# A change to a kernel

A Trainium2 kernel in raw Bass. Each change is traced through the code before it is run; then its result is given, and at the end why.

## The inputs

From the reference program:

~~~python
kernel_name = 'mk_adj_preln_d2_adj_r2_2f3a7f'
~~~

The reference program's inputs, by name, type and shape:

~~~text
x: float32 [4096, 128]
adj: float32 [4096, 4096]
L0_gnn_weight: float32 [128, 128]
L0_gnn_bias: float32 [128]
L1_gnn_weight: float32 [256, 128]
L1_gnn_bias: float32 [128]
~~~

## The kernel

This version passes the check below. Parts that the changes do not touch are left out, as marked.

~~~python
from contextlib import ExitStack
import numpy as np
import concourse.bass as bass
from concourse import mybir
F32 = mybir.dt.float32
F32R = mybir.dt.float32r
I32 = mybir.dt.int32
ACT = mybir.ActivationFunctionType
ALU = mybir.AluOpType
AX_X = mybir.AxisListType.X
P = 128
N = 4096
D = 128
TILES = N // P
BLOCK = 1024
BLOCKS = N // BLOCK
BT = BLOCK // P
PAIRS = TILES // 2
BANK = 512
HALVES = BLOCK // BANK
UNIT = 2 * BLOCK
SLOTS = 8
HI_BUFS, LO_BUFS = 4, 4
LAYER_UNITS = BLOCKS * PAIRS
LN_EPS = 1e-5
MIN_NORM = 1e-15
BALL = float(np.float32(1.0 - 1e-5))
ATANH_CLIP = float(np.float32(1.0 - 1e-7))
ATANH_BALL = float(0.5 * (np.log1p(np.float64(np.float32(BALL))) - np.log1p(-np.float64(np.float32(BALL)))))
SERIES_BELOW = 0.3
SERIES = [1.0 / (2 * k + 1) for k in range(1, 8)]
KEPT_ORDER = [8, 9, 10, 11, 0, 1, 2, 3, 4, 5, 6, 7, 12, 13, 14, 15]
PLAIN_ORDER = list(range(PAIRS))
KEPT_LOADS = list(range(0, 8))
W0T, W0, W1_SELF, W1_AGG, EYE, CENTER, CONSTS = range(7)
def two_layers(nc, x, x_t, adj_units, consts, bias0, bias1, out):
    with ExitStack() as ctx:
        def sb(name, shape, dt=F32):
            return ctx.enter_context(nc.sbuf_tensor(name, shape, dt))
        def sem(name):
            return ctx.enter_context(nc.semaphore(name))
        ring = sb("ring", [P, SLOTS, UNIT])
        adj_hi = sb("adj_hi", [P, HI_BUFS, UNIT], F32R)
        adj_lo = sb("adj_lo", [P, LO_BUFS, UNIT], F32R)
        x_rows = sb("x_rows", [P, TILES, D])
        h_rows = sb("h_rows", [P, TILES, D])
        feat_hi = sb("feat_hi", [P, TILES, D], F32R)
        feat_lo = sb("feat_lo", [P, TILES, D], F32R)
        tmp_a = sb("tmp_a", [P, BT, D])
        tmp_b = sb("tmp_b", [P, BT, D])
        tmp_c = sb("tmp_c", [P, BT, D])
        cst = sb("cst", [P, CONSTS, D])
        b0_col = sb("b0_col", [P, 1])
        b0_row = sb("b0_row", [P, D])
        b1_row = sb("b1_row", [P, D])
        ones = sb("ones", [P, P])
        b0_sq = sb("b0_sq", [P, 1])
        v_col = sb("v_col", [P, 1])
        bs = sb("bs", [P, 8])
        bn6 = sb("bn6", [P, TILES, 6])
        mv = sb("mv", [P, TILES, 2])
        S = 40
        sc = sb("sc", [P, S, TILES])
        root_tmp = sb("root_tmp", [P, 3, TILES])
        ps_ = sb("ps_", [P, 16, BT])
        half_b = sb("half_b", [P, 2, BT])
        mhalf_b = sb("mhalf_b", [P, BT])
        psum = ctx.enter_context(nc.psum_tensor("psum", [P, 8, BANK], F32))
        turned = psum[:, 4:6, :].rearrange("p a b -> p (a b)")
        prod = psum[:, 6:8, :].rearrange("p a b -> p (a b)")
        const_loaded = sem("const_loaded")
        xt_loaded = [sem(f"xt_loaded{c}") for c in range(BLOCKS)]
        x_loaded = sem("x_loaded")
        slot_loaded = [sem(f"slot_loaded{s}") for s in range(SLOTS)]
        made = sem("made")
        setup_v = sem("setup_v")
# ... lines 77 to 80 left out
        relued = sem("relued")
        squared = sem("squared")
        projected = sem("projected")
        kept = sem("kept")
        reduced = sem("reduced")
        row_v = sem("row_v")
        row_a = sem("row_a")
        tangent = sem("tangent")
        feat_hi_ready = sem("feat_hi_ready")
        feat_lo_ready = sem("feat_lo_ready")
        hi_ready = sem("hi_ready")
        lo_ready = sem("lo_ready")
        unit_done = sem("unit_done")
# ... lines 94 to 101 left out
        stored = sem("stored")
        ident = cst[:, EYE, :]
        def ring_pair(slot):
            return ring[:, slot, :]
        xt_sb = ring[:, 6:8, :].rearrange("p a b -> p (a b)")
        ut = [ring[:, 5, i * BLOCK:(i + 1) * BLOCK] for i in range(2)]
        ut_sq = [ring[:, 4, i * BLOCK:(i + 1) * BLOCK] for i in range(2)]
        mx_sq = [tmp_a, tmp_b]
        cen = psum[:, 0:2, :].rearrange("p a b -> p (a b)")
        u_norm2 = psum[:, 2, 0:TILES]
        mx_dot_b = psum[:, 3, 0:TILES]
        setup_ps = psum[:, 0, 0:2]
        block = ctx.enter_context(nc.Block())
        @block.sync
        def _(sp):
            sp.dma_start(cst[:, :, :], consts).then_inc(const_loaded, 16)
            sp.dma_start(b0_col[:, :], bias0.rearrange("(d a) -> d a", a=1)).then_inc(const_loaded, 16)
            sp.dma_start(b0_row[:, :], bias0.rearrange("(a d) -> a d", a=1).broadcast_to([P, D])).then_inc(const_loaded, 16)
            sp.dma_start(b1_row[:, :], bias1.rearrange("(a d) -> a d", a=1).broadcast_to([P, D])).then_inc(const_loaded, 16)
            for c in range(BLOCKS):
                sp.dma_start(xt_sb[:, c * BLOCK:(c + 1) * BLOCK], x_t[:, c * BLOCK:(c + 1) * BLOCK]).then_inc(xt_loaded[c], 16)
            sp.dma_start(x_rows[:, :, :], x.rearrange("(t p) d -> p t d", p=P)).then_inc(x_loaded, 16)
            def load(slot, unit):
                sp.dma_start(ring_pair(slot), adj_units[unit]).then_inc(slot_loaded[slot], 16)
            for u in range(4):
                load(u, u)
            sp.wait_ge(projected, BLOCKS)
            for u in range(4, SLOTS):
                load(u, u)
            for u in range(SLOTS, PAIRS):
                sp.wait_ge(lo_ready, u - SLOTS + 1)
                load(u % SLOTS, u)
            with sp.Fori(1, BLOCKS) as b:
                for u in range(PAIRS):
                    sp.wait_ge(lo_ready, b * PAIRS + (u - SLOTS + 1))
                    load(u % SLOTS, b * PAIRS + u)
            for k in KEPT_LOADS:
                sp.wait_ge(lo_ready, LAYER_UNITS + k % 4 + 1 + 4 * (k // 4))
                load(k % 4, (BLOCKS - 1) * PAIRS + k)
            with sp.Fori(1, BLOCKS) as b:
                for u in range(PAIRS):
                    sp.wait_ge(lo_ready, b * PAIRS + (LAYER_UNITS + u - SLOTS + 1))
                    load(u % SLOTS, b * (-PAIRS) + ((BLOCKS - 1) * PAIRS + u))
        @block.gpsimd
        def _(pool):
            nc.gpsimd.memset(ones[:, :], 1.0).then_inc(made, 1)
            nc.gpsimd.memset(half_b[:, :, :], 0.5).then_inc(made, 1)
            nc.gpsimd.memset(mhalf_b[:, :], -0.5).then_inc(made, 1)
            pool.wait_ge(made, 3)
            pool.wait_ge(setup_v, 3)
            nc.gpsimd.tensor_tensor(bs[:, 1:2], bs[:, 0:1], half_b[:, 0, 0:1], ALU.pow).then_inc(setup_g, 1)
            with pool.Fori(1, BLOCKS + 1) as b:
                pool.wait_ge(post_v, (b - 1) * POST_V + POSTV["sums"])
                nc.gpsimd.tensor_tensor(ps_[:, 2:4, :], ps_[:, 0:2, :], half_b[:, :, :], ALU.pow).then_inc(post_g, 1)
                pool.wait_ge(post_v, (b - 1) * POST_V + POSTV["var"])
                nc.gpsimd.tensor_tensor(ps_[:, 12, :], ps_[:, 11, :], mhalf_b[:, :], ALU.pow).then_inc(post_g, 1)
        @block.tensor
        def _(pe):
            pe.wait_ge(const_loaded, 64)
            pe.wait_ge(made, 3)
            pe.wait_ge(setup_v, 1)
            nc.tensor.matmul(setup_ps[:, 0:1], cst[:, W0, :], b0_col[:, :], start=True, stop=True)
            nc.tensor.matmul(setup_ps[:, 1:2], ones[:, :], b0_sq[:, :], start=True, stop=True).then_inc(setup_p, 1)
            pe.wait_ge(setup_v, 3)
            def center(c):
                pe.wait_ge(xt_loaded[c], 16)
                if c:
                    pe.wait_ge(relued, c)
                for h in range(HALVES):
                    q = slice(h * BANK, (h + 1) * BANK)
                    mm = nc.tensor.matmul(cen[:, q], cst[:, CENTER, :], xt_sb[:, c * BLOCK + h * BANK:c * BLOCK + (h + 1) * BANK],
                                          start=True, stop=True)
                mm.then_inc(centered, 1)
            def project(c):
                mx = turned if c % 2 == 0 else prod
                pe.wait_ge(relued, c + 1)
                if c >= 2:
                    pe.wait_ge(kept, 2 * (c - 1))
                for t in range(BT):
                    ut_t = ut[c % 2][:, t * P:(t + 1) * P]
                    nc.tensor.matmul(mx[:, t * D:(t + 1) * D], ut_t, cst[:, W0T, :], start=True, stop=True)
                    n = c * BT + t
                    nc.tensor.matmul(mx_dot_b[:, n:n + 1], ut_t, v_col[:, :], start=True, stop=True)
                pe.wait_ge(squared, c + 1)
                for t in range(BT):
                    n = c * BT + t
                    mm = nc.tensor.matmul(u_norm2[:, n:n + 1], ut_sq[c % 2][:, t * P:(t + 1) * P], ones[:, 0:1], start=True, stop=True)
                mm.then_inc(projected, 1)
            center(0)
            for c in range(BLOCKS):
                if c + 1 < BLOCKS:
                    center(c + 1)
                project(c)
            def multiply(n0, b, order, feat_waits, hooks):
                acc0 = (b % 2) * HALVES
                for u, k in enumerate(order):
                    if u in hooks:
                        hooks[u]()
                    if k in feat_waits:
                        pe.wait_ge(feat_hi_ready, feat_waits[k])
                        pe.wait_ge(feat_lo_ready, feat_waits[k])
                    hb, lb = u % HI_BUFS, u % LO_BUFS
                    for part, ready, buf in (("hi", hi_ready, adj_hi[:, hb, :]), ("lo", lo_ready, adj_lo[:, lb, :])):
                        pe.wait_ge(ready, n0 + u + 1)
                        for e in range(2):
                            for w in ((feat_hi, feat_lo) if part == "hi" else (feat_hi,)):
                                for h in range(HALVES):
                                    mm = nc.tensor.matmul(psum[:, acc0 + h, :], w[:, 2 * k + e, :],
                                                          buf[:, e * BLOCK + h * BANK:e * BLOCK + (h + 1) * BANK],
                                                          start=(u == 0 and part == "hi" and e == 0 and w is feat_hi),
                                                          stop=(u == PAIRS - 1 and part == "lo" and e == 1))
                    mm.then_inc(unit_done, 1)
            def turn(src, waits):
                for s, v in waits:
                    pe.wait_ge(s, v)
                for t in range(BT):
                    mm = nc.tensor.transpose(turned[:, t * P:(t + 1) * P], src[:, t, :], ident)
                mm.then_inc(turn_done, 1)
            pe.wait_ge(kept, 2 * BLOCKS)
            pe.wait_ge(row_v, ROW["sums"])
            multiply(0, 0, PLAIN_ORDER, {0: 1, 4: 2, 8: 3, 12: 4}, {})
            with pe.Fori(1, BLOCKS) as b:
                multiply(b * PAIRS, b, PLAIN_ORDER, {}, {
                    1: lambda: turn(tmp_a, [(acc_read, b)])})
            multiply(LAYER_UNITS, 0, KEPT_ORDER, {8: BLOCKS + 1, 0: BLOCKS + 2, 4: BLOCKS + 3, 12: BLOCKS + 4}, {
                1: lambda: turn(tmp_a, [(acc_read, BLOCKS)])})
            def last_products(n):
                pe.wait_ge(last_a, 2 * n)
                for t in range(BT):
                    nc.tensor.matmul(prod[:, t * D:(t + 1) * D], tmp_b[:, t, :], cst[:, W1_SELF, :], start=True, stop=False)
                    mm = nc.tensor.matmul(prod[:, t * D:(t + 1) * D], tmp_a[:, t, :], cst[:, W1_AGG, :], start=False, stop=True)
                mm.then_inc(last_p, 1)
            with pe.Fori(1, BLOCKS) as b:
                multiply(b * PAIRS + LAYER_UNITS, b, PLAIN_ORDER, {}, {
                    1: lambda: turn(tmp_c, [(last_v, (b - 1) * LAST_V + LASTV["h"])]),
                    3: lambda: last_products(b)})
            turn(tmp_c, [(last_v, (BLOCKS - 1) * LAST_V + LASTV["h"])])
            last_products(BLOCKS)
        @block.scalar
        def _(act):
            act.wait_ge(setup_v, 4)
            nc.scalar.activation(bs[:, 3:4], bs[:, 2:3], ACT.Tanh).then_inc(setup_a, 1)
            for c in range(BLOCKS + 1):
                if c < BLOCKS:
                    act.wait_ge(centered, c + 1)
                    if c >= 2:
                        act.wait_ge(projected, c - 1)
                    nc.scalar.activation(ut[c % 2], cen, ACT.Relu).then_inc(relued, 1)
                    act.wait_ge(relued, c + 1)
                    nc.scalar.activation(ut_sq[c % 2], ut[c % 2], ACT.Square).then_inc(squared, 1)
                if c:
                    k = c - 1
                    mx = turned if k % 2 == 0 else prod
                    act.wait_ge(projected, k + 1)
                    nc.scalar.activation(h_rows[:, k * BT:(k + 1) * BT, :].rearrange("p t d -> p (t d)"), mx, ACT.Copy).then_inc(kept, 1)
                    if k >= 2:
                        act.wait_ge(reduced, k - 1)
                    nc.scalar.activation(mx_sq[k % 2][:, :, :].rearrange("p t d -> p (t d)"), mx, ACT.Square).then_inc(kept, 1)
            act.wait_ge(row_v, ROW["ln1_in"])
            nc.scalar.activation(sc[:, 9, :], sc[:, 8, :], ACT.Ln).then_inc(row_a, 1)
            act.wait_ge(row_v, ROW["tanh_in"])
            nc.scalar.activation(sc[:, 11, :], sc[:, 10, :], ACT.Tanh).then_inc(row_a, 1)
            act.wait_ge(row_v, ROW["ln2_in"])
            nc.scalar.activation(sc[:, 13, :], sc[:, 12, :], ACT.Ln).then_inc(row_a, 1)
            def split_hi(n, u, slot, loads, first=False):
                if loads is not None:
                    act.wait_ge(slot_loaded[slot], loads * 16)
                if not first:
                    act.wait_ge(unit_done, n - HI_BUFS + 1)
                nc.scalar.activation(adj_hi[:, u % HI_BUFS, :], ring_pair(slot), ACT.Copy).then_inc(hi_ready, 1)
            def copy_acc(count_before, dst, b):
                act.wait_ge(unit_done, count_before)
                acc = psum[:, ((b - 1) % 2) * HALVES:((b - 1) % 2) * HALVES + HALVES, :] if isinstance(b, int) else \
                    psum[:, bass.ds(((b + 1) % 2) * HALVES, HALVES), :]
                return nc.scalar.activation(dst[:, :, :].rearrange("p t d -> p (t d)"), acc.rearrange("p a b -> p (a b)"), ACT.Copy)
            for u, k in enumerate(PLAIN_ORDER):
                if u % 4 == 0:
                    c = u // 4
                    rows = slice(c * BT, (c + 1) * BT)
                    act.wait_ge(tangent, c + 1)
                    nc.scalar.activation(feat_hi[:, rows, :], h_rows[:, rows, :], ACT.Copy).then_inc(feat_hi_ready, 1)
                split_hi(u, u, u % SLOTS, u // SLOTS + 1, first=u < HI_BUFS)
            nc.scalar.activation(bs[:, 7:8], bs[:, 2:3], ACT.Tanh).then_inc(setup_a, 1)
            def post(b, step):
                base = (b - 1) * POST_A
                if step == 0:
                    i = copy_acc(b * PAIRS, tmp_a, b)
                    i.then_inc(acc_read, 1)
                elif step == 1:
                    act.wait_ge(turn_done, b)
                    nc.scalar.activation(tmp_b[:, :, :].rearrange("p t d -> p (t d)"), turned, ACT.Square).then_inc(post_a, 1)
                elif step == 2:
                    nc.scalar.activation(tmp_c[:, :, :].rearrange("p t d -> p (t d)"), turned, ACT.Relu).then_inc(post_a, 1)
                elif step == 3:
                    act.wait_ge(post_a, base + 2)
                    nc.scalar.activation(tmp_a[:, :, :].rearrange("p t d -> p (t d)"),
                                         tmp_c[:, :, :].rearrange("p t d -> p (t d)"), ACT.Square).then_inc(post_a, 1)
                elif step == 4:
                    act.wait_ge(post_v, (b - 1) * POST_V + POSTV["tanh_in"])
                    nc.scalar.activation(ps_[:, 8, :], ps_[:, 7, :], ACT.Tanh).then_inc(post_a, 1)
            POST_AT = {3: [0], 5: [1], 6: [2, 3], 11: [4]}
            with act.Fori(1, BLOCKS) as b:
                for u in range(PAIRS):
                    for step in POST_AT.get(u, []):
                        post(b, step)
                    split_hi(b * PAIRS + u, u, u % SLOTS, b * 2 + (u // SLOTS + 1))
            def feat_split(c, count):
                rows = slice(c * BT, (c + 1) * BT)
                nc.scalar.activation(feat_hi[:, rows, :], h_rows[:, rows, :], ACT.Relu).then_inc(feat_hi_ready, 1)
            PRE = 2 * BLOCKS
            for u, k in enumerate(KEPT_ORDER):
                n = LAYER_UNITS + u
                if u == 0:
                    act.wait_ge(unit_done, LAYER_UNITS - 4)
                    act.wait_ge(post_v, (BLOCKS - 2) * POST_V + POSTV["h"])
                    feat_split(2, 1)
                if u == 1:
# ... lines 319 to 326 left out
                if u == 13:
                    act.wait_ge(post_v, (BLOCKS - 1) * POST_V + POSTV["h"])
                    feat_split(3, 4)
            def last(b, step):
                if step == 0:
                    copy_acc(b * PAIRS + LAYER_UNITS, tmp_a, b).then_inc(last_a, 1)
                elif step == 1:
                    act.wait_ge(turn_done, b + BLOCKS)
                    nc.scalar.activation(tmp_b[:, :, :].rearrange("p t d -> p (t d)"), turned, ACT.Copy).then_inc(last_a, 1)
                else:
                    act.wait_ge(last_v, (b - 1) * LAST_V + LASTV["y"])
                    act.dma_start(out_blocks[b * -1 + BLOCKS], tmp_c[:, :, :]).then_inc(stored, 16)
            out_blocks = out.rearrange("(g t p) d -> g p t d", p=P, t=BT)
            LAST_AT = {3: 0, 5: 1, 11: 2}
# ... lines 341 to 347 left out
            for step in range(3):
                last(BLOCKS, step)
            act.wait_ge(stored, 16 * BLOCKS)
        @block.vector
        def _(dve):
            V = nc.vector
            def steps(s, names):
                state = {"n": 0}
                def done(ins, name=None):
                    ins.then_inc(s, 1)
                    state["n"] += 1
                    if name:
                        assert names[name] == state["n"], (name, state["n"])
                    return state["n"]
                return done
            dve.wait_ge(const_loaded, 64)
            V.tensor_tensor(b0_sq[:, :], b0_col[:, :], b0_col[:, :], ALU.mult).then_inc(setup_v, 1)
            dve.wait_ge(setup_p, 1)
            V.tensor_copy(v_col[:, :], setup_ps[:, 0:1]).then_inc(setup_v, 1)
            V.tensor_copy(bs[:, 0:1], setup_ps[:, 1:2]).then_inc(setup_v, 1)
            dve.wait_ge(setup_g, 1)
            V.tensor_scalar(bs[:, 2:3], bs[:, 1:2], MIN_NORM, None, ALU.max).then_inc(setup_v, 1)
            dve.wait_ge(setup_a, 1)
            V.tensor_scalar(bs[:, 4:5], bs[:, 3:4], BALL, None, ALU.min).then_inc(setup_v, 1)
            dve.wait_ge(setup_v, 5)
            V.reciprocal(bs[:, 5:6], bs[:, 2:3]).then_inc(setup_v, 1)
            V.tensor_tensor(bs[:, 6:7], bs[:, 4:5], bs[:, 4:5], ALU.mult).then_inc(setup_v, 1)
            dve.wait_ge(setup_v, 6)
            V.tensor_tensor(bs[:, 0:1], bs[:, 4:5], bs[:, 5:6], ALU.mult).then_inc(setup_v, 1)
            cb, y2 = bs[:, 0:1], bs[:, 6:7]
            dve.wait_ge(setup_v, 8)
            done = steps(row_v, ROW)
            dve.wait_ge(x_loaded, 16)
            for t in range(TILES):
                i = V.bn_stats(bn6[:, t, :], x_rows[:, t, :])
            done(i, "bn")
            dve.wait_ge(row_v, ROW["bn"])
            for t in range(TILES):
                i = V.bn_aggr(mv[:, t, :], bn6[:, t, :])
            done(i, "aggr")
            for c in range(BLOCKS):
                dve.wait_ge(kept, 2 * (c + 1))
                V.tensor_reduce(sc[:, 2, c * BT:(c + 1) * BT], mx_sq[c % 2][:, :, :], AX_X, ALU.add).then_inc(reduced, 1)
            dve.wait_ge(row_v, ROW["aggr"])
            V.tensor_scalar(sc[:, 0, :], mv[:, :, 1], LN_EPS, None, ALU.add)
            dve.wait_ge(projected, BLOCKS)
            V.tensor_copy(sc[:, 1, :], u_norm2)
            MB = sc[:, 14, :]
            dve.wait_ge(reduced, BLOCKS)
            done(V.tensor_copy(MB, mx_dot_b), "sums")
            def r(i):
                return sc[:, i, :]
            def need(n):
                dve.wait_ge(row_v, n)
            def artanh(w, ratio, t, ln_name, ln_out, ln_count):
                done(V.tensor_scalar(r(t), r(w), -1.0, 1.0, ALU.mult, ALU.add))
                n = done(V.tensor_tensor(r(t + 3), r(w), r(w), ALU.mult))
                need(n)
# ... lines 406 to 441 left out
            RSTD, UN, MN_ = r(3), r(4), r(5)
# ... lines 443 to 454 left out
            done(V.tensor_tensor(r(10), r(22), r(27), ALU.mult), "tanh_in")
# ... lines 456 to 461 left out
            PN = r(30)
# ... lines 463 to 492 left out
            done(V.tensor_scalar(r(6), r(21), 0.0, None, ALU.max), "zn2")
# ... lines 494 to 499 left out
            n = done(V.reciprocal(r(20), r(39)))
            artanh(19, 12, 23, "ln2_in", 13, 3)
            n = done(V.tensor_tensor(r(21), r(27), r(20), ALU.mult))
            need(n)
            done(V.tensor_tensor(r(22), r(21), r(33), ALU.mult))
            n = done(V.tensor_tensor(r(35), r(21), r(34), ALU.mult))
            need(n)
            done(V.tensor_tensor(r(36), r(22), r(32), ALU.mult))
            n = done(V.tensor_scalar(r(37), r(35), cb, None, ALU.mult))
            need(n)
            def split_lo(n, u, slot, first=False):
                dve.wait_ge(hi_ready, n + 1)
                if not first:
                    dve.wait_ge(unit_done, n - LO_BUFS + 1)
                V.tensor_tensor(adj_lo[:, u % LO_BUFS, :], ring_pair(slot), adj_hi[:, u % HI_BUFS, :].bitcast(F32),
                                ALU.subtract).then_inc(lo_ready, 1)
            bias_part = [tmp_a, tmp_b]
            def tangent_of(c):
                rows = slice(c * BT, (c + 1) * BT)
                V.tensor_tensor(bias_part[c % 2][:, :, :], b0_row[:, None, :].broadcast_to([P, BT, D]),
                                r(37)[:, rows, None].broadcast_to([P, BT, D]), ALU.mult).then_inc(row_v, 1)
                need(ROW_END + c + 1)
                for t in range(BT):
                    j = c * BT + t
                    i = V.scalar_tensor_tensor(out=h_rows[:, j, :], in0=h_rows[:, j, :], scalar=sc[:, 36, j:j + 1],
                                               in1=bias_part[c % 2][:, t, :], op0=ALU.mult, op1=ALU.add)
                i.then_inc(tangent, 1)
            def tangent_lo(c):
                rows = slice(c * BT, (c + 1) * BT)
                dve.wait_ge(feat_hi_ready, c + 1)
                V.tensor_tensor(feat_lo[:, rows, :], h_rows[:, rows, :], feat_hi[:, rows, :].bitcast(F32),
                                ALU.subtract).then_inc(feat_lo_ready, 1)
            ROW_END = n
            assert ROW_END == ROW["end"], ROW_END
            tangent_of(0)
            tangent_lo(0)
            for u in range(PAIRS):
                split_lo(u, u, u % SLOTS, first=u < LO_BUFS)
                if u % 4 == 0 and u // 4 + 1 < BLOCKS:
                    tangent_of(u // 4 + 1)
                if u % 4 == 3 and u // 4 + 1 < BLOCKS:
                    tangent_lo(u // 4 + 1)
            def post(b, step):
                v0, a0, g0 = (b - 1) * POST_V, (b - 1) * POST_A, (b - 1) * 2
                t0 = (b - 1) * BT
                q = lambda i: ps_[:, i, :]
                def did(ins, name):
                    ins.then_inc(post_v, 1)
                if step == 0:
                    dve.wait_ge(post_a, a0 + 1)
                    did(V.tensor_reduce(q(0), tmp_b[:, :, :], AX_X, ALU.add), "s2")
                elif step == 1:
                    dve.wait_ge(post_a, a0 + 3)
                    did(V.tensor_reduce(q(1), tmp_a[:, :, :], AX_X, ALU.add), "sums")
                elif step == 2:
                    dve.wait_ge(post_g, g0 + 1)
                    did(V.tensor_scalar(q(4), q(2), MIN_NORM, None, ALU.max), "un")
                    did(V.tensor_scalar(q(5), q(2), ATANH_BALL, None, ALU.min), "clipped")
                    dve.wait_ge(post_v, v0 + 4)
                    did(V.reciprocal(q(6), q(4)), "run")
                    dve.wait_ge(post_v, v0 + 5)
                    did(V.tensor_tensor(q(9), q(5), q(6), ALU.mult), "c1")
                    dve.wait_ge(post_v, v0 + 6)
                    did(V.tensor_tensor(q(10), q(9), q(3), ALU.mult), "rn0")
                    dve.wait_ge(post_v, v0 + 7)
                    did(V.tensor_scalar(q(7), q(10), MIN_NORM, None, ALU.max), "tanh_in")
                elif step == 3:
                    dve.wait_ge(post_v, v0 + 8)
                    did(V.reciprocal(q(13), q(7)), "rrn")
                    dve.wait_ge(post_v, v0 + 9)
                    did(V.tensor_tensor(q(14), q(13), q(9), ALU.mult), "c2")
                    dve.wait_ge(post_v, v0 + 10)
                    dve.wait_ge(post_a, a0 + 4)
                    did(V.scalar_tensor_tensor(out=q(15), in0=q(8), scalar=BALL, in1=q(14), op0=ALU.min, op1=ALU.mult), "c")
                    dve.wait_ge(post_v, v0 + 11)
                    for t in range(BT):
                        i = V.scalar_tensor_tensor(out=x_rows[:, t0 + t, :], in0=tmp_c[:, t, :], scalar=ps_[:, 15, t:t + 1],
                                                   in1=x_rows[:, t0 + t, :], op0=ALU.mult, op1=ALU.add)
                    did(i, "x1")
                elif step == 4:
                    for t in range(BT):
                        i = V.bn_stats(bn6[:, t, :], x_rows[:, t0 + t, :])
                    did(i, "bn")
                elif step == 5:
                    for t in range(BT):
                        i = V.bn_aggr(mv[:, t, :], bn6[:, t, :])
                    did(i, "aggr")
                    dve.wait_ge(post_v, v0 + 14)
                    did(V.tensor_scalar(q(11), mv[:, 0:BT, 1], LN_EPS, None, ALU.add), "var")
                elif step == 6:
                    dve.wait_ge(post_g, g0 + 2)
                    for t in range(BT):
                        i = V.tensor_scalar(h_rows[:, t0 + t, :], x_rows[:, t0 + t, :], mv[:, t, 0:1], ps_[:, 12, t:t + 1],
                                            ALU.subtract, ALU.mult)
                    did(i, "h")
            def before_post(b, step):
                if step in (4, 5):
                    dve.wait_ge(post_v, (b - 1) * POST_V + {4: 12, 5: 13}[step])
            POST_AT = {5: 0, 6: 1, 8: 2, 11: 3, 12: 4, 13: 5, 15: 6}
            with dve.Fori(1, BLOCKS) as b:
                for u in range(PAIRS):
                    before_post(b, POST_AT.get(u))
                    split_lo(b * PAIRS + u, u, u % SLOTS)
                    if u in POST_AT:
                        post(b, POST_AT[u])
            def feat_split(c, count):
                rows = slice(c * BT, (c + 1) * BT)
                dve.wait_ge(feat_hi_ready, BLOCKS + count)
                V.scalar_tensor_tensor(out=feat_lo[:, rows, :].rearrange("p t d -> p (t d)"),
                                       in0=h_rows[:, rows, :].rearrange("p t d -> p (t d)"), scalar=0.0,
                                       in1=feat_hi[:, rows, :].bitcast(F32).rearrange("p t d -> p (t d)"),
                                       op0=ALU.max, op1=ALU.subtract).then_inc(feat_lo_ready, 1)
            for u, k in enumerate(KEPT_ORDER):
                if u == 0:
                    feat_split(2, 1)
# ... lines 615 to 625 left out
            def last(b, step):
                v0 = (b - 1) * LAST_V
                rows = bass.ds(b * -BT + TILES, BT) if not isinstance(b, int) else slice(TILES - b * BT, TILES - b * BT + BT)
                if step == 0:
                    V.tensor_scalar(tmp_c[:, :, :], h_rows[:, rows, :], 0.0, None, ALU.max).then_inc(last_v, 1)
                else:
                    dve.wait_ge(last_p, b)
                    V.tensor_tensor(tmp_c[:, :, :], prod.rearrange("p (t d) -> p t d", d=D),
                                    b1_row[:, None, :].broadcast_to([P, BT, D]), ALU.add).then_inc(last_v, 1)
                    dve.wait_ge(last_v, v0 + 2)
                    V.scalar_tensor_tensor(out=tmp_c[:, :, :].rearrange("p t d -> p (t d)"),
                                           in0=tmp_c[:, :, :].rearrange("p t d -> p (t d)"), scalar=0.0,
                                           in1=x_rows[:, rows, :].rearrange("p t d -> p (t d)"),
                                           op0=ALU.max, op1=ALU.add).then_inc(last_v, 1)
            with dve.Fori(1, BLOCKS) as b:
                for u in range(PAIRS):
                    split_lo(b * PAIRS + (LAYER_UNITS + u), u, u % SLOTS)
                    if u == 0:
                        last(b, 0)
                    if u == 8:
                        last(b, 1)
                dve.wait_ge(stored, b * 16)
            last(BLOCKS, 0)
            last(BLOCKS, 1)
ROW = {"bn": 1, "aggr": 2, "sums": 3, "roots": 15, "ln1_in": 27, "tanh_in": 40, "zn2": 64, "zn": 76, "ln2_in": 83, "end": 100}
POSTV = {"sums": 2, "tanh_in": 8, "var": 15, "h": 16}
POST_V, POST_A = 16, 4
LASTV = {"h": 1, "y": 3}
LAST_V = 3
KEPT_POST_AT = {5: 0, 6: 1, 8: 2, 9: 3, 10: 4, 11: 5, 12: 6}
def kernel(x, adj, L0_gnn_weight, L0_gnn_bias, L1_gnn_weight, L1_gnn_bias):
    import concourse.bacc as bacc
    from concourse.bass_utils import run_bass_kernel_spmd
    x, adj, w0, w1 = (np.ascontiguousarray(a) for a in (x, adj, L0_gnn_weight, L1_gnn_weight))
    units = adj.reshape(BLOCKS, BLOCK, PAIRS, 2, P).transpose(0, 2, 4, 3, 1)
    units = np.ascontiguousarray(units).reshape(LAYER_UNITS, P, UNIT)
    eye = np.eye(D, dtype=np.float32)
    center = eye - np.float32(1.0 / D)
    consts = np.ascontiguousarray(np.stack([w0.T, w0, w1[:D], w1[D:], eye, center], axis=1))
    arrays = {
        "x": x, "x_t": np.ascontiguousarray(x.T), "adj_units": units, "consts": consts,
        "bias0": np.ascontiguousarray(L0_gnn_bias), "bias1": np.ascontiguousarray(L1_gnn_bias),
    }
    nc = bacc.Bacc("TRN2", target_bir_lowering=False, num_devices=1, dynamic_dma_scratch_size=1024)
    args = [nc.dram_tensor(k, a.shape, mybir.dt.from_np(a.dtype), kind="ExternalInput").ap() for k, a in arrays.items()]
    args.append(nc.dram_tensor("out", (N, D), F32, kind="ExternalOutput").ap())
    two_layers(nc, *args)
    got = run_bass_kernel_spmd(nc, [arrays], core_ids=[0])
    return got.results[0]["out"]
~~~

## The check

Each version is built for the chip and then run in the instruction-level simulator with its race detector on. The run must end, and the outputs must be finite and agree with the reference within bounds. A version can fail by a data race, a semaphore race, a deadlock, NaN or inf, wrong values, a read of memory that it has not written, or a refusal by the build. The simulator fills memory that was never written with NaN and refuses most reads of bytes that still belong to an earlier tile.

## Change 1, to the kernel above

~~~diff
--- before.py
+++ after.py
@@ -27,8 +27,8 @@
 BALL = float(np.float32(1.0 - 1e-5))
 ATANH_CLIP = float(np.float32(1.0 - 1e-7))
 ATANH_BALL = float(0.5 * (np.log1p(np.float64(np.float32(BALL))) - np.log1p(-np.float64(np.float32(BALL)))))
-SERIES_BELOW = 0.3
-SERIES = [1.0 / (2 * k + 1) for k in range(1, 8)]
+SERIES_BELOW = 0.2
+SERIES = [1.0 / (2 * k + 1) for k in range(1, 6)]
 KEPT_ORDER = [8, 9, 10, 11, 0, 1, 2, 3, 4, 5, 6, 7, 12, 13, 14, 15]
 PLAIN_ORDER = list(range(PAIRS))
 KEPT_LOADS = list(range(0, 8))
@@ -55,7 +55,7 @@
         b1_row = sb("b1_row", [P, D])
         ones = sb("ones", [P, P])
         b0_sq = sb("b0_sq", [P, 1])
-        v_col = sb("v_col", [P, 1])
+        w0t_v = sb("w0t_v", [P, D + 1])
         bs = sb("bs", [P, 8])
         bn6 = sb("bn6", [P, TILES, 6])
         mv = sb("mv", [P, TILES, 2])
@@ -107,9 +107,9 @@
         ut = [ring[:, 5, i * BLOCK:(i + 1) * BLOCK] for i in range(2)]
         ut_sq = [ring[:, 4, i * BLOCK:(i + 1) * BLOCK] for i in range(2)]
         mx_sq = [tmp_a, tmp_b]
-        cen = psum[:, 0:2, :].rearrange("p a b -> p (a b)")
-        u_norm2 = psum[:, 2, 0:TILES]
-        mx_dot_b = psum[:, 3, 0:TILES]
+        cen = [psum[:, 2 * i:2 * i + 2, :].rearrange("p a b -> p (a b)") for i in range(2)]
+        mx_all = psum[:, 4:8, :].rearrange("p a (i c) -> p (a i) c", c=2 * D)
+        mx = mx_all[:, :, 0:D]
         setup_ps = psum[:, 0, 0:2]
         block = ctx.enter_context(nc.Block())
         @block.sync
@@ -165,27 +165,25 @@
             pe.wait_ge(setup_v, 3)
             def center(c):
                 pe.wait_ge(xt_loaded[c], 16)
-                if c:
-                    pe.wait_ge(relued, c)
+                if c >= 2:
+                    pe.wait_ge(relued, c - 1)
                 for h in range(HALVES):
                     q = slice(h * BANK, (h + 1) * BANK)
-                    mm = nc.tensor.matmul(cen[:, q], cst[:, CENTER, :], xt_sb[:, c * BLOCK + h * BANK:c * BLOCK + (h + 1) * BANK],
+                    mm = nc.tensor.matmul(cen[c % 2][:, q], cst[:, CENTER, :], xt_sb[:, c * BLOCK + h * BANK:c * BLOCK + (h + 1) * BANK],
                                           start=True, stop=True)
                 mm.then_inc(centered, 1)
             def project(c):
-                mx = turned if c % 2 == 0 else prod
                 pe.wait_ge(relued, c + 1)
-                if c >= 2:
-                    pe.wait_ge(kept, 2 * (c - 1))
+                if c == 0:
+                    pe.wait_ge(setup_v, 3)
+                else:
+                    pe.wait_ge(kept, 2 * c)
+                    pe.wait_ge(reduced, 2 * c - 1)
                 for t in range(BT):
-                    ut_t = ut[c % 2][:, t * P:(t + 1) * P]
-                    nc.tensor.matmul(mx[:, t * D:(t + 1) * D], ut_t, cst[:, W0T, :], start=True, stop=True)
-                    n = c * BT + t
-                    nc.tensor.matmul(mx_dot_b[:, n:n + 1], ut_t, v_col[:, :], start=True, stop=True)
+                    nc.tensor.matmul(mx_all[:, t, 0:D + 1], ut[c % 2][:, t * P:(t + 1) * P], w0t_v[:, :], start=True, stop=True)
                 pe.wait_ge(squared, c + 1)
                 for t in range(BT):
-                    n = c * BT + t
-                    mm = nc.tensor.matmul(u_norm2[:, n:n + 1], ut_sq[c % 2][:, t * P:(t + 1) * P], ones[:, 0:1], start=True, stop=True)
+                    mm = nc.tensor.matmul(mx_all[:, t, D + 1:D + 2], ut_sq[c % 2][:, t * P:(t + 1) * P], ones[:, 0:1], start=True, stop=True)
                 mm.then_inc(projected, 1)
             center(0)
             for c in range(BLOCKS):
@@ -218,12 +216,12 @@
                     mm = nc.tensor.transpose(turned[:, t * P:(t + 1) * P], src[:, t, :], ident)
                 mm.then_inc(turn_done, 1)
             pe.wait_ge(kept, 2 * BLOCKS)
-            pe.wait_ge(row_v, ROW["sums"])
-            multiply(0, 0, PLAIN_ORDER, {0: 1, 4: 2, 8: 3, 12: 4}, {})
+            pe.wait_ge(reduced, 2 * BLOCKS)
+            multiply(0, 0, PLAIN_ORDER, {g // 2: i + 1 for i, g in enumerate(GROUPS[:-1])}, {})
             with pe.Fori(1, BLOCKS) as b:
                 multiply(b * PAIRS, b, PLAIN_ORDER, {}, {
                     1: lambda: turn(tmp_a, [(acc_read, b)])})
-            multiply(LAYER_UNITS, 0, KEPT_ORDER, {8: BLOCKS + 1, 0: BLOCKS + 2, 4: BLOCKS + 3, 12: BLOCKS + 4}, {
+            multiply(LAYER_UNITS, 0, KEPT_ORDER, {8: NG + 1, 0: NG + 2, 4: NG + 3, 12: NG + 4}, {
                 1: lambda: turn(tmp_a, [(acc_read, BLOCKS)])})
             def last_products(n):
                 pe.wait_ge(last_a, 2 * n)
@@ -239,6 +237,12 @@
             last_products(BLOCKS)
         @block.scalar
         def _(act):
+            def split_hi(n, u, slot, loads, first=False):
+                if loads is not None:
+                    act.wait_ge(slot_loaded[slot], loads * 16)
+                if not first:
+                    act.wait_ge(unit_done, n - HI_BUFS + 1)
+                nc.scalar.activation(adj_hi[:, u % HI_BUFS, :], ring_pair(slot), ACT.Copy).then_inc(hi_ready, 1)
             act.wait_ge(setup_v, 4)
             nc.scalar.activation(bs[:, 3:4], bs[:, 2:3], ACT.Tanh).then_inc(setup_a, 1)
             for c in range(BLOCKS + 1):
@@ -246,41 +250,37 @@
                     act.wait_ge(centered, c + 1)
                     if c >= 2:
                         act.wait_ge(projected, c - 1)
-                    nc.scalar.activation(ut[c % 2], cen, ACT.Relu).then_inc(relued, 1)
+                    nc.scalar.activation(ut[c % 2], cen[c % 2], ACT.Relu).then_inc(relued, 1)
                     act.wait_ge(relued, c + 1)
                     nc.scalar.activation(ut_sq[c % 2], ut[c % 2], ACT.Square).then_inc(squared, 1)
                 if c:
                     k = c - 1
-                    mx = turned if k % 2 == 0 else prod
                     act.wait_ge(projected, k + 1)
-                    nc.scalar.activation(h_rows[:, k * BT:(k + 1) * BT, :].rearrange("p t d -> p (t d)"), mx, ACT.Copy).then_inc(kept, 1)
+                    nc.scalar.activation(h_rows[:, k * BT:(k + 1) * BT, :], mx, ACT.Copy).then_inc(kept, 1)
                     if k >= 2:
-                        act.wait_ge(reduced, k - 1)
-                    nc.scalar.activation(mx_sq[k % 2][:, :, :].rearrange("p t d -> p (t d)"), mx, ACT.Square).then_inc(kept, 1)
+                        act.wait_ge(reduced, 2 * (k - 1))
+                    nc.scalar.activation(mx_sq[k % 2][:, :, :], mx, ACT.Square).then_inc(kept, 1)
+            for u in range(HI_BUFS):
+                split_hi(u, u, u, 1, first=True)
             act.wait_ge(row_v, ROW["ln1_in"])
             nc.scalar.activation(sc[:, 9, :], sc[:, 8, :], ACT.Ln).then_inc(row_a, 1)
             act.wait_ge(row_v, ROW["tanh_in"])
             nc.scalar.activation(sc[:, 11, :], sc[:, 10, :], ACT.Tanh).then_inc(row_a, 1)
             act.wait_ge(row_v, ROW["ln2_in"])
             nc.scalar.activation(sc[:, 13, :], sc[:, 12, :], ACT.Ln).then_inc(row_a, 1)
-            def split_hi(n, u, slot, loads, first=False):
-                if loads is not None:
-                    act.wait_ge(slot_loaded[slot], loads * 16)
-                if not first:
-                    act.wait_ge(unit_done, n - HI_BUFS + 1)
-                nc.scalar.activation(adj_hi[:, u % HI_BUFS, :], ring_pair(slot), ACT.Copy).then_inc(hi_ready, 1)
             def copy_acc(count_before, dst, b):
                 act.wait_ge(unit_done, count_before)
                 acc = psum[:, ((b - 1) % 2) * HALVES:((b - 1) % 2) * HALVES + HALVES, :] if isinstance(b, int) else \
                     psum[:, bass.ds(((b + 1) % 2) * HALVES, HALVES), :]
                 return nc.scalar.activation(dst[:, :, :].rearrange("p t d -> p (t d)"), acc.rearrange("p a b -> p (a b)"), ACT.Copy)
-            for u, k in enumerate(PLAIN_ORDER):
-                if u % 4 == 0:
-                    c = u // 4
-                    rows = slice(c * BT, (c + 1) * BT)
-                    act.wait_ge(tangent, c + 1)
-                    nc.scalar.activation(feat_hi[:, rows, :], h_rows[:, rows, :], ACT.Copy).then_inc(feat_hi_ready, 1)
-                split_hi(u, u, u % SLOTS, u // SLOTS + 1, first=u < HI_BUFS)
+            for u in range(HI_BUFS, PAIRS + HI_BUFS):
+                if u - HI_BUFS in GROUP_AT:
+                    for g in GROUP_AT[u - HI_BUFS]:
+                        rows = slice(GROUPS[g], GROUPS[g + 1])
+                        act.wait_ge(tangent, g + 1)
+                        nc.scalar.activation(feat_hi[:, rows, :], h_rows[:, rows, :], ACT.Copy).then_inc(feat_hi_ready, 1)
+                if u < PAIRS:
+                    split_hi(u, u, u % SLOTS, u // SLOTS + 1)
             nc.scalar.activation(bs[:, 7:8], bs[:, 2:3], ACT.Tanh).then_inc(setup_a, 1)
             def post(b, step):
                 base = (b - 1) * POST_A
@@ -360,10 +360,17 @@
                         assert names[name] == state["n"], (name, state["n"])
                     return state["n"]
                 return done
+            def split_lo(n, u, slot, first=False):
+                dve.wait_ge(hi_ready, n + 1)
+                if not first:
+                    dve.wait_ge(unit_done, n - LO_BUFS + 1)
+                V.tensor_tensor(adj_lo[:, u % LO_BUFS, :], ring_pair(slot), adj_hi[:, u % HI_BUFS, :].bitcast(F32),
+                                ALU.subtract).then_inc(lo_ready, 1)
             dve.wait_ge(const_loaded, 64)
             V.tensor_tensor(b0_sq[:, :], b0_col[:, :], b0_col[:, :], ALU.mult).then_inc(setup_v, 1)
             dve.wait_ge(setup_p, 1)
-            V.tensor_copy(v_col[:, :], setup_ps[:, 0:1]).then_inc(setup_v, 1)
+            V.tensor_copy(w0t_v[:, D:D + 1], setup_ps[:, 0:1])
+            V.tensor_copy(w0t_v[:, 0:D], cst[:, W0T, :]).then_inc(setup_v, 1)
             V.tensor_copy(bs[:, 0:1], setup_ps[:, 1:2]).then_inc(setup_v, 1)
             dve.wait_ge(setup_g, 1)
             V.tensor_scalar(bs[:, 2:3], bs[:, 1:2], MIN_NORM, None, ALU.max).then_inc(setup_v, 1)
@@ -377,24 +384,28 @@
             cb, y2 = bs[:, 0:1], bs[:, 6:7]
             dve.wait_ge(setup_v, 8)
             done = steps(row_v, ROW)
-            dve.wait_ge(x_loaded, 16)
-            for t in range(TILES):
-                i = V.bn_stats(bn6[:, t, :], x_rows[:, t, :])
-            done(i, "bn")
-            dve.wait_ge(row_v, ROW["bn"])
-            for t in range(TILES):
-                i = V.bn_aggr(mv[:, t, :], bn6[:, t, :])
+            MB = sc[:, 14, :]
+            for c in range(BLOCKS):
+                batch = slice(c * BT, (c + 1) * BT)
+                if c == 0:
+                    dve.wait_ge(x_loaded, 16)
+                for t in range(c * BT, (c + 1) * BT):
+                    i = V.bn_stats(bn6[:, t, :], x_rows[:, t, :])
+                done(i, f"bn{c}")
+                dve.wait_ge(projected, c + 1)
+                V.tensor_copy(sc[:, 1, batch], mx_all[:, :, D + 1])
+                V.tensor_copy(MB[:, batch], mx_all[:, :, D]).then_inc(reduced, 1)
+                dve.wait_ge(kept, 2 * (c + 1))
+                V.tensor_reduce(sc[:, 2, batch], mx_sq[c % 2][:, :, :], AX_X, ALU.add).then_inc(reduced, 1)
+                dve.wait_ge(row_v, ROW[f"bn{c}"])
+                for t in range(c * BT, (c + 1) * BT):
+                    i = V.bn_aggr(mv[:, t, :], bn6[:, t, :])
             done(i, "aggr")
-            for c in range(BLOCKS):
-                dve.wait_ge(kept, 2 * (c + 1))
-                V.tensor_reduce(sc[:, 2, c * BT:(c + 1) * BT], mx_sq[c % 2][:, :, :], AX_X, ALU.add).then_inc(reduced, 1)
+            for u in range(LO_BUFS):
+                split_lo(u, u, u, first=True)
             dve.wait_ge(row_v, ROW["aggr"])
-            V.tensor_scalar(sc[:, 0, :], mv[:, :, 1], LN_EPS, None, ALU.add)
-            dve.wait_ge(projected, BLOCKS)
-            V.tensor_copy(sc[:, 1, :], u_norm2)
-            MB = sc[:, 14, :]
-            dve.wait_ge(reduced, BLOCKS)
-            done(V.tensor_copy(MB, mx_dot_b), "sums")
+            dve.wait_ge(reduced, 2 * BLOCKS)
+            done(V.tensor_scalar(sc[:, 0, :], mv[:, :, 1], LN_EPS, None, ALU.add), "sums")
             def r(i):
                 return sc[:, i, :]
             def need(n):
@@ -507,38 +518,38 @@
             done(V.tensor_tensor(r(36), r(22), r(32), ALU.mult))
             n = done(V.tensor_scalar(r(37), r(35), cb, None, ALU.mult))
             need(n)
-            def split_lo(n, u, slot, first=False):
-                dve.wait_ge(hi_ready, n + 1)
-                if not first:
-                    dve.wait_ge(unit_done, n - LO_BUFS + 1)
-                V.tensor_tensor(adj_lo[:, u % LO_BUFS, :], ring_pair(slot), adj_hi[:, u % HI_BUFS, :].bitcast(F32),
-                                ALU.subtract).then_inc(lo_ready, 1)
             bias_part = [tmp_a, tmp_b]
-            def tangent_of(c):
-                rows = slice(c * BT, (c + 1) * BT)
-                V.tensor_tensor(bias_part[c % 2][:, :, :], b0_row[:, None, :].broadcast_to([P, BT, D]),
-                                r(37)[:, rows, None].broadcast_to([P, BT, D]), ALU.mult).then_inc(row_v, 1)
-                need(ROW_END + c + 1)
-                for t in range(BT):
-                    j = c * BT + t
+            def tangent_of(g):
+                rows, n = slice(GROUPS[g], GROUPS[g + 1]), GROUPS[g + 1] - GROUPS[g]
+                V.tensor_tensor(bias_part[g % 2][:, 0:n, :], b0_row[:, None, :].broadcast_to([P, n, D]),
+                                r(37)[:, rows, None].broadcast_to([P, n, D]), ALU.mult).then_inc(row_v, 1)
+                need(ROW_END + g + 1)
+                for t in range(n):
+                    j = GROUPS[g] + t
                     i = V.scalar_tensor_tensor(out=h_rows[:, j, :], in0=h_rows[:, j, :], scalar=sc[:, 36, j:j + 1],
-                                               in1=bias_part[c % 2][:, t, :], op0=ALU.mult, op1=ALU.add)
+                                               in1=bias_part[g % 2][:, t, :], op0=ALU.mult, op1=ALU.add)
                 i.then_inc(tangent, 1)
-            def tangent_lo(c):
-                rows = slice(c * BT, (c + 1) * BT)
-                dve.wait_ge(feat_hi_ready, c + 1)
+            def tangent_lo(g):
+                rows = slice(GROUPS[g], GROUPS[g + 1])
+                dve.wait_ge(feat_hi_ready, g + 1)
                 V.tensor_tensor(feat_lo[:, rows, :], h_rows[:, rows, :], feat_hi[:, rows, :].bitcast(F32),
                                 ALU.subtract).then_inc(feat_lo_ready, 1)
             ROW_END = n
             assert ROW_END == ROW["end"], ROW_END
             tangent_of(0)
+            tangent_of(1)
             tangent_lo(0)
-            for u in range(PAIRS):
-                split_lo(u, u, u % SLOTS, first=u < LO_BUFS)
-                if u % 4 == 0 and u // 4 + 1 < BLOCKS:
-                    tangent_of(u // 4 + 1)
-                if u % 4 == 3 and u // 4 + 1 < BLOCKS:
-                    tangent_lo(u // 4 + 1)
+            tangent_of(2)
+            tangent_lo(1)
+            for u in range(LO_BUFS, PAIRS):
+                split_lo(u, u, u % SLOTS)
+                if u - LO_BUFS == 0:
+                    tangent_lo(2)
+                for g in (3, 4):
+                    if u - LO_BUFS == {3: 1, 4: 4}[g]:
+                        tangent_of(g)
+                    if u - LO_BUFS == {3: 3, 4: 6}[g]:
+                        tangent_lo(g)
             def post(b, step):
                 v0, a0, g0 = (b - 1) * POST_V, (b - 1) * POST_A, (b - 1) * 2
                 t0 = (b - 1) * BT
@@ -604,7 +615,7 @@
                         post(b, POST_AT[u])
             def feat_split(c, count):
                 rows = slice(c * BT, (c + 1) * BT)
-                dve.wait_ge(feat_hi_ready, BLOCKS + count)
+                dve.wait_ge(feat_hi_ready, NG + count)
                 V.scalar_tensor_tensor(out=feat_lo[:, rows, :].rearrange("p t d -> p (t d)"),
                                        in0=h_rows[:, rows, :].rearrange("p t d -> p (t d)"), scalar=0.0,
                                        in1=feat_hi[:, rows, :].bitcast(F32).rearrange("p t d -> p (t d)"),
@@ -647,11 +658,15 @@
                 dve.wait_ge(stored, b * 16)
             last(BLOCKS, 0)
             last(BLOCKS, 1)
-ROW = {"bn": 1, "aggr": 2, "sums": 3, "roots": 15, "ln1_in": 27, "tanh_in": 40, "zn2": 64, "zn": 76, "ln2_in": 83, "end": 100}
+ROW = {"bn0": 1, "bn1": 2, "bn2": 3, "bn3": 4, "aggr": 5, "sums": 6, "roots": 18, "ln1_in": 30, "tanh_in": 41,
+       "zn2": 65, "zn": 77, "ln2_in": 84, "end": 99}
 POSTV = {"sums": 2, "tanh_in": 8, "var": 15, "h": 16}
 POST_V, POST_A = 16, 4
 LASTV = {"h": 1, "y": 3}
 LAST_V = 3
+GROUPS = [0, 2, 8, 16, 24, 32]
+GROUP_AT = {0: [0, 1], 1: [2], 4: [3], 7: [4]}
+NG = len(GROUPS) - 1
 KEPT_POST_AT = {5: 0, 6: 1, 8: 2, 9: 3, 10: 4, 11: 5, 12: 6}
 def kernel(x, adj, L0_gnn_weight, L0_gnn_bias, L1_gnn_weight, L1_gnn_bias):
     import concourse.bacc as bacc
~~~

### Trace

1. Diff, in order.
 - Constants: `SERIES_BELOW` 0.2, `SERIES` 5 terms instead of 7.
 - Buffers: `v_col` becomes `w0t_v` [128, 129].
 - PSUM: `cen` becomes two views (banks 0-1, 2-3). `mx_all` covers banks 4-7 as 8 tiles of 256 columns: product 0:128, dot 128, norm 129.
 - PE: new waits in `center` and `project`, a 129-column matmul, new start waits and feature waits for `multiply`, and NG offsets.
 - ACT: `split_hi` moves up, four early splits, feature copies by group, `reduced` wait 2*(k-1).
 - DVE: `split_lo` moves up, `w0t_v` filled, statistics per block, four early low splits, tangents over five groups.
 - Tables: `ROW`, `GROUPS`, `GROUP_AT`, `NG`.

2. Space. Growth is 512 bytes per partition. Sum: ring 65536, adj_hi and adj_lo 65536, four row buffers 65536, tmp 12288, cst 3072, b rows 1024, ones 512, bn6 768, mv 256, sc 5120, root_tmp 384, ps_ 512, halves 96, and small ones about 40 plus the new 516. That is about 221.2 thousand bytes. Against 229376 less the 1024 scratch, over 6 KiB remain.

3. Is `w0t_v` complete before PE reads it? DVE writes column 128 without an increment, then columns 0:128 with `setup_v` reaching 2, then `bs[:, 0:1]` reaching 3. The Trainium skill's TensorE page calls the DVE queue strict FIFO, and its VectorE page says the next op does not start until the pipe empties, so 3 covers both copies. `project(0)` waits for 3, and `cst` was waited on with 64. Setup PSUM bank 0 is read by DVE before 3, and `center(0)` follows that wait. The setup count still runs to 8.

4. Matmul shapes. Output `mx_all[:, t, 0:129]` is 516 bytes inside a 1 KiB half bank; operands are both fp32. Tiles t=0 and t=1 share bank 4. Each matmul is a complete group with `start=True`; the skill's PSUM page says this clears bits, not data, so tile 0 survives tile 1, and the column 129 write leaves the products intact.

5. `cen` reuse. `center(2)` writes banks 0-1 after `relued` 1, when ACT has read block 0. `center(3)` waits for 2, which covers block 1. While ACT reads cen[0], PE writes cen[1], in other banks.

6. `mx` reuse, now a single buffer. `project(1)` waits for `kept` 2 and `reduced` 1; `project(3)` for 6 and 5. DVE increments `reduced` after the dot copy (2c+1) and after the reduce (2c+2). So 2c-1 is the copy of block c-1, and the norm copy before it is covered by queue order. ACT's Copy and Square of block c-1 give `kept` 2c. Writes after reads are closed.

7. Does this phase circulate? PE order: center0, center1, project0, center2, project1, center3, project2, project3. ACT trip 1 needs centered 2, then projected 1, and gives kept 2. `project(1)` needs relued 2 from that trip. ACT trip 3 (k=2) waits for reduced 2, the reduce of block 0, and trip 4 for 4. DVE block c needs projected c+1 and kept 2(c+1), which ACT gives without needing that DVE block. It progresses. `mx_sq` reuse is closed by 2*(k-1). `ut` and `ut_sq` keep `projected, c - 1`.

8. PSUM reads side by side: after `projected` c+1, ACT reads `mx` columns 0:128 of banks 4-7 while DVE reads columns 128 and 129 of the same banks. Nothing orders the two readers. The skill's PSUM page says that ScalarE and VectorE reads of one bank and quadrant can collide on silicon even at disjoint columns. The old version kept the dot and norm in banks 2 and 3. No bytes are written by either reader, so this is no conventional race; whether the check flags read against read is not shown by the code. This stays the main open risk.

9. Statistics. Row counts: bn0..bn3 = 1..4, the final `bn_aggr` 5, sums 6. Each aggregate batch waits for its own bn count. Before use, `reduced` 8 and `row_v` 5 are waited on. sc rows 1, 14 and 2 are filled in all four 8-column slices; row 0 gets the variance sum.

10. ROW distances: sums to roots 12 as before, roots to ln1_in 12, ln1_in to tanh_in 11 (was 13), then 24, 12, 7, and 15 to end (was 17). Two terms fewer after each ln input fit both drops. The body of artanh is partly left out. Truncation at 0.2 is about 0.2^12/13, near 3e-10, harmless.

11. Early splits. ACT copies slots 0-3 after `slot_loaded` 16; these do not overlap ut (5), ut_sq (4) or xt (6-7). `hi_ready` reaches 4 before the first Ln, without needing DVE rows. DVE then makes lo 0-3. SP loads unit 8 into slot 0 after `lo_ready` 1, which itself followed `hi_ready` 1.

12. Groups. Feature waits become {0:1, 1:2, 4:3, 8:4, 12:5}; tiles 0-1, 2-7, 8-15, 16-23, 24-31 match those first units. DVE: tangent 0, 1, lo 0 (needs feat_hi 1), tangent 2, lo 1 (needs 2). ACT at u=4 waits for tangents 1 and 2, copies both groups, then `split_hi(4)` waits for unit_done 1. PE unit 0 has hi, lo and features: no cycle.

13. Middle and last trips. ACT u=5 copies group 2 (tangent 3 issued); DVE at u=4 then finishes lo 2, so unit 4 can run. DVE u=5 makes tangent 3; at u=7 lo 3 waits for feat_hi 4, given at ACT u=8 after `split_hi(7)` needs only unit_done 4. DVE u=8 makes tangent 4; `split_lo(8)` before it needs hi_ready 9, hence unit_done 5, available with lo 2. DVE u=10 needs feat_hi 5, given at ACT u=11 after `split_hi(10)`, unit_done 7. Units 8 and 12 follow. ACT trips 16-19 do nothing.

14. Temporaries. Could tangent 2 overwrite tmp_a under tangent 0? lo 0 waited for feat_hi 1, which followed tangent 1. Tangent 3 on tmp_b follows lo 1, tangent 4 follows lo 2. The largest group is 8 tiles, filling tmp exactly. Waits are `ROW_END + g + 1`, 100 to 104, matching increments.

15. Later layers. First-layer feature counts end at 5 each; PE waits NG+1..NG+4 and `feat_split` waits NG+count, 6 to 9. The calls in left-out lines are not judged. PE starts `multiply` after kept 8 and reduced 8, so banks 0-7 are free.

16. Weighing: counts, reuse and progress all close. The riskiest new access by bytes is the rewrite of banks 4-7 in `project`, closed by `pe.wait_ge(kept, 2 * c)` and `pe.wait_ge(reduced, 2 * c - 1)`. The unordered ACT and DVE reads of those banks could count as a bank conflict, the leading alternative. The forecast is a pass.

Verdict before the run: it passes the check (chance of passing: 68 in 100).

### Result

The version failed with a data race.

~~~text
PsumBankConflict: PSUM bank conflict (core 0): DVE READ(psum) and the earlier Activation READ(psum) both use PSUM bank 4, partitions 0-31, and nothing orders them: the earlier instruction is Activation instruction #7 and engine DVE is only synchronized with Activation instructions through #3.
Prior Instruction I-1676 : ACT Activation out=[dt.float32@tmp_a_set:[[1024, 128], [1, 1024]]] in=[dt.float32@psum_set+2048:[[4096, 128], [256, 8], [1, 128]], 0, 1, 0] func=ActivationFunctionType.Square  update:S[kept]++1
Current Instruction I-2127 : DVE TensorCopy wait:S[projected]>=1 out=[dt.float32@sc_set+32:[[1280, 128], [1, 8]]] in=[dt.float32@psum_set+2177:[[4096, 128], [256, 8]]] 
~~~

## Trying a fix

Step 8 already found it: DVE copy I-2127 reads column 129 (`psum_set+2177`) of bank 4 after only `projected>=1`, unordered with Activation's Square I-1676, instruction #7. Moving the existing `kept` wait above both copies supplies the order for `MB` too, in every block.

~~~diff
--- before.py
+++ after.py
@@ -394,7 +394,7 @@
                 done(i, f"bn{c}")
                 dve.wait_ge(projected, c + 1)
+                dve.wait_ge(kept, 2 * (c + 1))
                 V.tensor_copy(sc[:, 1, batch], mx_all[:, :, D + 1])
                 V.tensor_copy(MB[:, batch], mx_all[:, :, D]).then_inc(reduced, 1)
-                dve.wait_ge(kept, 2 * (c + 1))
                 V.tensor_reduce(sc[:, 2, batch], mx_sq[c % 2][:, :, :], AX_X, ALU.add).then_inc(reduced, 1)
                 dve.wait_ge(row_v, ROW[f"bn{c}"])
~~~

`kept` 2(c+1) puts both ACT reads before the DVE copies; `reduced` 2c+1, awaited by `project(c + 1)`, puts those copies before ACT's next read. ACT reaches `kept` 2(c+1) needing at most `reduced` 2(c-1), from block c-2, so no cycle arises. Counts and space are unchanged. The remaining risk is a second fault hidden in the regrouped tangents or left-out lines; a pass is likely. Chance of passing: 85 in 100.

The patched version passed the check.

The run confirms that the moved `kept` wait satisfies the check, while the order through `reduced` was there before; the patched version was not run on a chip. The patch cures the fault and gives up the overlap of the two DVE copies with ACT's Copy and Square of the same block. The forecast's "needing at most `reduced` 2(c-1), from block c-2" is false: `project(c)` waits for `reduced` 2c-1, from block c-1, when c is above 0. Still no cycle arises.

## Why change 1 failed

The rule comes from the checker's message and agrees with the Trainium skill's PSUM page: two engines must not use one bank and quadrant unordered, even when both only read.

Before the change, DVE read `u_norm2` and `mx_dot_b` in banks 2 and 3, away from ACT's reads in banks 0-1 and 4-7.

A chip would be harmed if the reads overlapped: the page measured error 1004 and mostly wrong data for ScalarE and VectorE reads, disjoint columns included.

The trace in hindsight. Step 8 found the exact pair of readers and wrote "Nothing orders the two readers", then left it with "whether the check flags read against read is not shown by the code". Step 16 ranked it below a pass. The argument that neither reader writes bytes does not matter to a bank rule.

One thing available before the run pointed to a failure. The skill's PSUM page includes reads against reads and gives measured wrong data. The code supplied the rest: the DVE copies wait only for `projected`, and their `kept` wait stands after them. Step 8 should have been the verdict.

Step 6 is right that PE's rewrite is closed, but it tested only writes after reads; its two waits serve the patched version unchanged. Step 16 then chose that closed access as the riskiest. Step 2 is right that the buffers fit.

To carry over. When a change packs results read by ScalarE and by VectorE into the same PSUM bank and 32-partition quadrant, look for a semaphore that orders the two readers with each other; a shared wait on the matmul does not, and disjoint columns do not help.
